# Order of the SP queue's token-tile loads and late expert-weight loads at the start of the routed phase

A Trainium2 kernel in raw Bass, reviewed for correctness before it was run.

## The reference

~~~python
import numpy as np
import jax
import jax.numpy as jnp
def _softmax(x, axis=-1):
    return jax.nn.softmax(x, axis=axis)
def _gelu(x):
    return jax.nn.gelu(x, approximate=True)
def _silu(x):
    return jax.nn.silu(x)
def _sigmoid(x):
    return jax.nn.sigmoid(x)
def _layernorm(x, axis=-1, eps=1e-05):
    m = jnp.mean(x, axis=axis, keepdims=True)
    v = jnp.var(x, axis=axis, keepdims=True)
    return (x - m) / jnp.sqrt(v + eps)
def _scatter_add(tgt, idx, src, axis=0):
    return tgt.at[idx].add(src)
def _segment_sum(src, seg, n):
    return jax.ops.segment_sum(src, seg, n)
kernel_name = 'mk_xattn_ffn_d1_seqx_r4_1a9166'
def setup_inputs(seed: int=0):
    np.random.seed(seed)
    _w = jnp.asarray
    def _rec_inputs():
        import jax
        import jax.numpy as jnp
        _rk = jax.random.key(seed)
        x = -0.0002928 + 1 * jax.random.normal(jax.random.fold_in(_rk, 1), (16, 100, 256), jnp.float32)
        _lenS = 100 - jax.random.randint(jax.random.fold_in(_rk, 7), (16,), 0, max(1, 100 // 4) + 1, jnp.int32)
        _lenS2 = 361 - jax.random.randint(jax.random.fold_in(_rk, 8), (16,), 0, max(1, 361 // 4) + 1, jnp.int32)
        _ctx_768P = jax.random.normal(jax.random.fold_in(_rk, 11), (16, 16, 192), jnp.float32)
        _ctx_768c = jax.random.dirichlet(jax.random.fold_in(_rk, 511), 0.3 * jnp.ones((16,), jnp.float32), (16, 361))
        _ctx_768t = jnp.einsum('bsk,bkd->bsd', _ctx_768c, _ctx_768P)
        _ctx_768t = _ctx_768t * jax.lax.rsqrt(jnp.mean(jnp.square(_ctx_768t)) + 1e-12) * 0.953939
        ctx_768 = 2.09791e-05 + 1.00001 * (_ctx_768t + 0.3 * jax.random.normal(jax.random.fold_in(_rk, 611), (16, 361, 192), jnp.float32))
        return (x, ctx_768)
    x, ctx_768 = _rec_inputs()
    def _L0_xattn_setup():
        import jax, jax.numpy as jnp
        import numpy as np
        B, LQ, LKV = (2, 512, 512)
        C, CTX, H, DK = (256, 192, 16, 64)
        SCALE = DK ** (-0.5)
        key = jax.random.key(seed)
        kx, ky, kq, kkv, kp, kb = jax.random.split(key, 6)
        return {'x': jax.random.normal(kx, (B, LQ, C), dtype=jnp.float32), 'y': jax.random.normal(ky, (B, LKV, CTX), dtype=jnp.float32), 'Wq': jax.random.normal(kq, (C, H * DK), dtype=jnp.float32) * C ** (-0.5), 'Wkv': jax.random.normal(kkv, (CTX, 2 * H * DK), dtype=jnp.float32) * CTX ** (-0.5), 'Wproj': jax.random.normal(kp, (H * DK, C), dtype=jnp.float32) * (H * DK) ** (-0.5), 'bproj': jax.random.normal(kb, (C,), dtype=jnp.float32) * 0.01}
    _L0_xattn_all = _L0_xattn_setup()
    _L0_xattn_in = {k: v for k, v in _L0_xattn_all.items() if k in ('Wq', 'Wkv', 'Wproj', 'bproj')}
    del _L0_xattn_all
    def _L0_ffn_setup():
        import jax, jax.numpy as jnp
        import numpy as np
        B, T, C, I, E = (4, 512, 256, 704, 7)
        def _swiglu(h, w1, w2, w3):
            return jax.nn.silu(h @ w1.T) * (h @ w3.T) @ w2.T
        key = jax.random.key(seed)
        ks = jax.random.split(key, 9)
        sc_c = 1.0 / np.sqrt(C)
        sc_i = 1.0 / np.sqrt(I)
        return {'x': jax.random.normal(ks[0], (B, T, C), jnp.float32), 'router_w': jax.random.normal(ks[1], (E, C), jnp.float32) * sc_c, 'routing_bias': jnp.zeros((E,), jnp.float32), 'sw1': jax.random.normal(ks[2], (I, C), jnp.float32) * sc_c, 'sw2': jax.random.normal(ks[3], (C, I), jnp.float32) * sc_i, 'sw3': jax.random.normal(ks[4], (I, C), jnp.float32) * sc_c, 'ew1': jax.random.normal(ks[5], (E, I, C), jnp.float32) * sc_c, 'ew2': jax.random.normal(ks[6], (E, C, I), jnp.float32) * sc_i, 'ew3': jax.random.normal(ks[7], (E, I, C), jnp.float32) * sc_c}
    _L0_ffn_all = _L0_ffn_setup()
    _L0_ffn_in = {k: v for k, v in _L0_ffn_all.items() if k in ('router_w', 'routing_bias', 'sw1', 'sw2', 'sw3', 'ew1', 'ew2', 'ew3')}
    del _L0_ffn_all
    return {'x': x, 'ctx_768': ctx_768, 'L0_xattn_Wq': _L0_xattn_in['Wq'], 'L0_xattn_Wkv': _L0_xattn_in['Wkv'], 'L0_xattn_Wproj': _L0_xattn_in['Wproj'], 'L0_xattn_bproj': _L0_xattn_in['bproj'], 'L0_ffn_router_w': _L0_ffn_in['router_w'], 'L0_ffn_routing_bias': _L0_ffn_in['routing_bias'], 'L0_ffn_sw1': _L0_ffn_in['sw1'], 'L0_ffn_sw2': _L0_ffn_in['sw2'], 'L0_ffn_sw3': _L0_ffn_in['sw3'], 'L0_ffn_ew1': _L0_ffn_in['ew1'], 'L0_ffn_ew2': _L0_ffn_in['ew2'], 'L0_ffn_ew3': _L0_ffn_in['ew3']}
def reference(x, ctx_768, L0_xattn_Wq, L0_xattn_Wkv, L0_xattn_Wproj, L0_xattn_bproj, L0_ffn_router_w, L0_ffn_routing_bias, L0_ffn_sw1, L0_ffn_sw2, L0_ffn_sw3, L0_ffn_ew1, L0_ffn_ew2, L0_ffn_ew3):
    import jax
    import jax.numpy as jnp
    def _L0_xattn_ref(x, y, Wq, Wkv, Wproj, bproj):
        import jax, jax.numpy as jnp
        import numpy as np
        B, LQ, LKV = (2, 512, 512)
        C, CTX, H, DK = (256, 192, 16, 64)
        SCALE = DK ** (-0.5)
        b, lq, _ = x.shape
        lkv = y.shape[1]
        q = (x @ Wq).reshape(b, lq, H, DK).transpose(0, 2, 1, 3)
        kv = (y @ Wkv).reshape(b, lkv, 2, H, DK).transpose(2, 0, 3, 1, 4)
        k, v = (kv[0], kv[1])
        atten = jax.nn.softmax(jnp.einsum('bhid,bhjd->bhij', q, k) * SCALE, axis=-1)
        res = jnp.einsum('bhij,bhjd->bhid', atten, v)
        res = res.transpose(0, 2, 1, 3).reshape(b, lq, H * DK)
        out = res @ Wproj + bproj
        return out
    def _L0_ffn_ref(x, router_w, routing_bias, sw1, sw2, sw3, ew1, ew2, ew3):
        import jax, jax.numpy as jnp
        import numpy as np
        B, T, C, I, E = (4, 512, 256, 704, 7)
        def _swiglu(h, w1, w2, w3):
            return jax.nn.silu(h @ w1.T) * (h @ w3.T) @ w2.T
        b, t, c = x.shape
        shared_out = _swiglu(x, sw1, sw2, sw3)
        logits = jnp.clip(x @ router_w.T + routing_bias, -50.0, 50.0)
        probs = jax.nn.sigmoid(logits)
        num_switched = 1
        topk_probs, topk_idx = jax.lax.top_k(probs, num_switched)
        topk_probs = jnp.clip(topk_probs, 1e-08, 1.0 - 1e-08)
        xf = x.reshape(-1, c)
        sel = topk_idx.reshape(-1)
        p = topk_probs.reshape(-1)
        switched = jnp.zeros_like(xf)
        n_experts = ew1.shape[0]
        for e in range(n_experts):
            y = _swiglu(xf, ew1[e], ew2[e], ew3[e])
            w = jnp.where(sel == e, p, 0.0)
            switched = switched + w[:, None] * y
        switched = switched.reshape(b, t, c)
        total_weight = 0.5 + topk_probs.sum(axis=-1)
        total_weight = jnp.clip(total_weight[..., None] + 1e-08, 0.5, 2.0)
        return 0.5 / total_weight * shared_out + switched / total_weight
    x = x + _L0_xattn_ref(_layernorm(x, axis=-1), ctx_768, L0_xattn_Wq, L0_xattn_Wkv, L0_xattn_Wproj, L0_xattn_bproj)
    x = x + _L0_ffn_ref(_layernorm(x, axis=-1), L0_ffn_router_w, L0_ffn_routing_bias, L0_ffn_sw1, L0_ffn_sw2, L0_ffn_sw3, L0_ffn_ew1, L0_ffn_ew2, L0_ffn_ew3)
    return x
_drawn_inputs = setup_inputs
def setup_inputs(seed=0):
    import zlib
    import numpy as np
    out = dict(_drawn_inputs(seed))
    spreads = {'L0_ffn_routing_bias': (0.0, 0.1)}
    factors = {}
    for name, (base, spread) in spreads.items():
        noise = np.random.default_rng([zlib.crc32(name.encode()), seed]).standard_normal(out[name].shape)
        drawn = base * np.exp(spread * noise) if base else spread * noise
        out[name] = jnp.asarray(drawn.astype(out[name].dtype))
    for name, factor in factors.items():
        out[name] = (out[name] * factor).astype(out[name].dtype)
    return out
~~~

## The kernel before

This version passed the check below.

Parts that the change does not touch are left out, as marked.

~~~python
from contextlib import ExitStack
import numpy as np
import concourse.bass as bass
from concourse import mybir
F32 = mybir.dt.float32
F32R = mybir.dt.float32r
U32 = mybir.dt.uint32
I32 = mybir.dt.int32
ACT = mybir.ActivationFunctionType
ALU = mybir.AluOpType
AX = mybir.AxisListType
B, LQ, C = 16, 100, 256
LKV, CTX = 361, 192
H, DK = 16, 64
HD = H * DK
PAIRS = H // 2
STEPS = B * PAIRS
PER = 2 * PAIRS
CC = C // 128
LKE = LKV + 1
NKT = 3
KT = -(-LKV // NKT)
LKA = LKE + 2
SCALE = float(DK) ** -0.5
EPS = 1e-5
VU = 2 * NKT
HALF = HD // 2
GROUPS = ((0, 4), (4, B))
V_BANKS = (7, 0, 1)
KQ_BANKS = (6, 4, 2, 3)
Q_AT = 384
WARM_UP = 11
E, I = 7, 704
IC = 6
IM = (IC - 1) * 128
IR = I - IM
T = 128
NT = (B * LQ + E * (T - 1)) // T
NT_MIN = (B * LQ + T - 1) // T
ROUNDS = (NT + 1) // 2
ROUNDS_MIN = (NT_MIN - 1) // 2
NTX = 2 * ROUNDS + 2
W13 = 2 * I
WROW = CC * W13 + IC * C
XW = C + 2
CHB = 4
CHN = CHB * LQ
CHUNKS = B // CHB
SATURATED = 16.64
EARLY = 3
WITH_WEIGHTS = E - 2
WS_PARTS = 4
SKIP = 8192.0
PARTS = dict(tri=LQ, ones=LQ, desc=E, jt=NT_MIN, before=E * E, upto=E * E, tidx=NTX, ids=B)
CN = sum(PARTS.values())
def const_slice(cst, name):
    at = 0
    for k, n in PARTS.items():
        if k == name:
            return cst[:, at:at + n]
        at += n
def constants():
# ... lines 63 to 67 left out
    full |= dict(tri=q[:, None] < q[None, :], ones=np.ones((LQ, LQ)), ids=q[:, None] + LQ * np.arange(B)[None, :] + 1)
    return np.concatenate([full[k].astype(np.float32) for k in PARTS], axis=1)
def build(nc, x, ylay, wq, wkv, wproj, bproj, eye, router, rbias, experts, consts, out):
    xs_dram = nc.dram_tensor("xs_dram", (NTX * T, XW), F32, kind="Internal").ap()
    with ExitStack() as ctx:
        def sb(name, shape, dt=F32):
            return ctx.enter_context(nc.sbuf_tensor(name, shape, dt))
        def sem(name):
            return ctx.enter_context(nc.semaphore(name))
        def sb_twice(name, shape, later):
            with ExitStack() as first:
                t = first.enter_context(nc.sbuf_tensor(name, shape, F32))
            t_later = ctx.enter_context(nc.sbuf_tensor(later, [128, CC * W13], F32R))
            ctx.enter_context(nc.sbuf_tensor(later + "_rest", [128, int(np.prod(shape[1:])) - CC * W13], F32))
            return t, t_later
        ident = sb("ident", [128, 128])
        x_sb, w_up_lo1 = sb_twice("x_sb", [LQ, B, C], "w_up_lo1")
# ... lines 85 to 99 left out
        def sb(name, shape, dt=F32):
            taken.append(int(np.prod(shape[1:])))
            return attention.enter_context(nc.sbuf_tensor(name, shape, dt))
# ... lines 103 to 133 left out
        def sb(name, shape, dt=F32):
            return shared.enter_context(nc.sbuf_tensor(name, shape, dt))
        sb("early_experts", [128, EARLY, WROW])
        x_hi = sb("x_hi", [128, CC, CHN], F32R)
        x_lo = sb("x_lo", [128, CC, CHN], F32R)
# ... lines 139 to 143 left out
        def sb(name, shape, dt=F32):
            return ctx.enter_context(nc.sbuf_tensor(name, shape, dt))
        w_ex = sb("w_ex", [128, E, WROW])
        shapes = dict(key=[LQ, B, E], onehot=[LQ, B, E], cum=[LQ, 2, B, E], cmp=[LQ, E, max(NT_MIN, E, NTX)], tmp=[LQ, B, E])
        with ExitStack() as first:
            key, onehot, cum, cmp, tmp = (first.enter_context(nc.sbuf_tensor(n, shape, F32)) for n, shape in shapes.items())
# ... lines 150 to 171 left out
        ps = ctx.enter_context(nc.psum_tensor("ps", [128, 8, 512], F32))
        ps_s, ps_t = ps[:, 0:2, :], ps[:, 2:4, :]
        ps_o, ps_y, ps_kq, ps_v = (ps[:, i, :] for i in range(4, 8))
        ld_id, ld_bp, ld_wq, ld_wp, ld_router, ld_wsh, ld_wex, ld_late, pads_ready, zero_ready, zero_done = (sem(n) for n in (
            "ld_id", "ld_bp", "ld_wq", "ld_wp", "ld_router", "ld_wsh", "ld_wex", "ld_late", "pads_ready", "zero_ready", "zero_done"))
        w_rounded, w_split, wp_hi_ready, wp_ready, wsh_hi_ready, wsh_ready = (sem(n) for n in (
            "w_rounded", "w_split", "wp_hi_ready", "wp_ready", "wsh_hi_ready", "wsh_ready"))
# ... lines 179 to 196 left out
        x_hi_ready, x_split, gu_in_psum, silu_ready, h_raw_ready, h_hi_ready, h_ready, down_ready, xacc_ready, base_stored = (sem(n) for n in (
            "x_hi_ready", "x_split", "gu_in_psum", "silu_ready", "h_raw_ready", "h_hi_ready", "h_ready", "down_ready", "xacc_ready", "base_stored"))
        xsT_in_psum, xsT_ready, rgu_in_psum, rsilu_ready, rh_ready, rhT_in_psum, rhT_ready, ry_in_psum, idx_ready, ry_ready = (sem(n) for n in (
            "xsT_in_psum", "xsT_ready", "rgu_in_psum", "rsilu_ready", "rh_ready", "rhT_in_psum", "rhT_ready", "ry_in_psum", "idx_ready", "ry_ready"))
        rw_hi_ready, rw_split, rw_split_last, xsT_hi_ready = (sem(n) for n in ("rw_hi_ready", "rw_split", "rw_split_last", "xsT_hi_ready"))
        ld_x = [sem(f"ld_x{i}") for i in range(4)]
        ld_wkv = [sem("ld_wk"), sem("ld_wv")]
        y_loaded, xs_loaded, y_added = ([sem(f"{n}{i}") for i in range(2)] for n in ("y_loaded", "xs_loaded", "y_added"))
        def tiles_in_use(eng):
            eng.wait_ge(tiles_known, 1)
            return eng.value_load(tiles_used[0:1, 0:1], min_val=NT_MIN, max_val=NT)
        def expert_of(eng, t):
            return eng.value_load(tile_ex[0:1, bass.ds(t, 1)], min_val=0, max_val=E - 1)
        def wait_late(eng, e):
            with eng.If(e > EARLY - 1):
                eng.wait_ge(ld_late, 16 * (E - EARLY))
        def up_part(e, k):
            return w_ex[:, bass.ds(e, 1), k * W13:(k + 1) * W13].rearrange("p o n -> p (o n)")
        def past(t, n):
            return not isinstance(t, int) or t > n
        def each_tile(eng, step, used):
            for t in range(3):
                step(t, t % 2)
            with eng.Fori(1, ROUNDS_MIN) as i:
                step(i * 2 + 1, 1)
                step(i * 2 + 2, 0)
            with eng.Fori(ROUNDS_MIN, ROUNDS) as i:
                for t, par in ((i * 2 + 1, 1), (i * 2 + 2, 0)):
                    with eng.If(used > t):
                        step(t, par)
                    with eng.If(used == t):
                        step(t, par, last=True)
        def each_chunk(eng, chunk, before_last=None):
            chunk(0, True)
            with eng.Fori(1, CHUNKS - 1) as c:
                chunk(c, True)
            if before_last:
                before_last()
            chunk(CHUNKS - 1, False)
        block = ctx.enter_context(nc.Block())
        def each_step(eng, step, after=None):
            for u in range(PER):
                step(0, u)
            with eng.Fori(1, B // 2 - 1) as it:
                for u in range(PER):
                    step(it, u)
            for u in range(PER + 3):
                step(B // 2 - 1, u)
                if after:
                    after(B // 2 - 1, u)
        def static(it):
            return isinstance(it, int)
        def steps_left(it, u, lag=0):
            return not static(it) or 0 <= it * PER + u - lag < STEPS
        @block.sync
        def _(sp):
            sp.dma_start(w_raw[:, 1], wkv[:, 1]).then_inc(ld_wkv[1], 16)
            sp.dma_start(w_raw[:, 0], wkv[:, 0]).then_inc(ld_wkv[0], 16)
            sp.dma_start(ident[:], eye).then_inc(ld_id, 16)
            sp.dma_start(wq_sb[:], wq.rearrange("(k p) n -> p k n", p=128)).then_inc(ld_wq, 16)
            for i in range(1, 4):
                sp.dma_start(x_sb[:, 4 * i:4 * i + 4, :], x.rearrange("b q c -> q b c")[:, 4 * i:4 * i + 4, :]).then_inc(ld_x[i], 16)
            sp.dma_start(y_raw[:, 1], ylay[:, 1]).then_inc(y_loaded[1], 16)
            sp.dma_start(bp_sb[:], bproj.partition_broadcast(LQ)).then_inc(ld_bp, 16)
            sp.dma_start(wp_raw[:], wproj.rearrange("(g p) n -> p g n", p=128)).then_inc(ld_wp, 16)
            sp.dma_start(router_sb[:], router.rearrange("(k p) e -> p k e", p=128)).then_inc(ld_router, 16)
            sp.dma_start(rb_sb[:], rbias.partition_broadcast(LQ)).then_inc(ld_router, 16)
            sp.dma_start(cst[:], consts).then_inc(ld_router, 16)
            sp.wait_ge(w_split, 3)
            sp.dma_start(w_sh[:], experts[0]).then_inc(ld_wsh, 16)
            sp.wait_ge(zero_ready, 1)
            sp.dma_start(xs_dram.rearrange("(t p) c -> p t c", p=T), zeros[:].unsqueeze(1).broadcast_to([T, NTX, XW])).then_inc(zero_done, 16)
            def load_y(b, par):
                sp.wait_ge(y_split, b - 1)
                sp.dma_start(y_raw[:, par], ylay[:, bass.ds(b, 1)].rearrange("p a k l -> p (a k) l")).then_inc(y_loaded[par], 16)
            with sp.Fori(1, B // 2) as it:
                for par in range(2):
                    load_y(2 * it + par, par)
            sp.wait_ge(x1_ready, B)
            for e in range(EARLY):
                sp.dma_start(w_ex[:, e, :], experts[e + 1]).then_inc(ld_wex, 16)
            def store_base(c):
                sp.wait_ge(xacc_ready, c * CHB + CHB)
                sp.dma_start(out.rearrange("b q c -> q b c")[:, bass.ds(c * CHB, CHB), :], x_sb[:, bass.ds(c * CHB, CHB), :]).then_inc(base_stored, 16)
            def load_tile(t, par):
                sp.dma_start(xs[:, par, :], xs_dram[bass.ds(t * T, T), :]).then_inc(xs_loaded[par], 16)
            def load_next(t, par, last=False):
                if last:
                    return
                if past(t, 1):
                    sp.wait_ge(xsT_ready, t)
                    load_tile(t + 1, 1 - par)
                if not past(t, 2):
                    for e in range(EARLY + t, EARLY + t + 1 if t < 2 else E):
                        sp.dma_start(w_ex[:, e, :], experts[e + 1]).then_inc(ld_late, 16)
            for c in range(CHUNKS):
                store_base(c)
                if c == 1:
                    sp.wait_ge(xs_written, 16 * B)
                    for t in range(2):
                        load_tile(t, t)
                if c == 2:
                    sp.wait_ge(xsT_ready, 1)
                    load_tile(2, 0)
            each_tile(sp, load_next, tiles_in_use(sp))
        @block.gpsimd
        def _(pool):
            pool.memset(one[:], 1.0)
            pool.memset(probs[:, :, :, LKV:LKA], 0.0).then_inc(pads_ready, 1)
            pool.memset(zeros[:], 0.0).then_inc(zero_ready, 1)
            pool.wait_ge(zero_ready, 1)
            def split_y_part(i, b, par):
                if i == 0:
                    pool.wait_ge(y_loaded[par], 8 * (b - par) + 16)
                    pool.tensor_tensor(ya_hi[:, par, :], y_raw[:, par, 0, :], one[:].broadcast_to([128, LKA]), ALU.mult)
                if i == 1:
                    pool.tensor_tensor(yb_hl[:, par, :], y_raw[:, par, 1, :], one[:].broadcast_to([128, LKA]), ALU.mult).then_inc(y_step, 1)
                if i == 2:
                    pool.wait_ge(y_step, 2 * b + 1)
                    pool.tensor_tensor(ya_lo[:, par, :], y_raw[:, par, 0, :], ya_hi[:, par, :].bitcast(F32), ALU.subtract).then_inc(y_step, 1)
                if i == 3:
                    pool.wait_ge(y_step, 2 * b + 2)
                    pool.tensor_tensor(yb_hl[64:128, par, :], y_raw[64:128, par, 1, :], yb_hl[64:128, par, :].bitcast(F32), ALU.subtract).then_inc(y_split, 1)
                    pool.wait_ge(y_split, b + 1)
            def split_y(b, par):
                for i in range(4):
                    split_y_part(i, b, par)
            def deviations(i):
                lo, hi = GROUPS[i]
                pool.wait_ge(aggr_ready, 2 * i + 2)
                pool.tensor_tensor(rstd[:, lo:hi], rstd[:, lo:hi], expo[:, lo:hi], ALU.pow).then_inc(rstd_ready, 1)
            split_y(0, 0)
            deviations(0)
            split_y(1, 1)
            pool.wait_ge(ld_bp, 16)
            def row_of(b):
                return x_sb[:, bass.ds(b, 1), :].rearrange("p o c -> p (o c)")
            def split_q(n1, g):
                pair = slice(2 * g, 2 * g + 2)
                pool.wait_ge(kq_hi_ready, n1)
                pool.tensor_tensor(q_hi[:, pair, :], q_raw[:, g % 2], one[:].unsqueeze(2).broadcast_to([128, 2, LQ]), ALU.mult).then_inc(q_hi_ready, 1)
                pool.wait_ge(q_hi_ready, n1)
                pool.tensor_tensor(q_lo[:, pair, :], q_raw[:, g % 2], q_hi[:, pair, :].bitcast(F32), ALU.subtract).then_inc(q_ready, 1)
            for g in range(PAIRS - 1):
                split_q(g + 1, g)
            def step(it, u):
                n, buf = it * PER + u, u % 2
                b = it * 2 + u // PAIRS
                if not (static(it) and n > STEPS - PAIRS):
                    split_q(n + PAIRS, (u - 1) % PAIRS)
                if steps_left(it, u):
                    pool.wait_ge(rinv_ready, n + 1)
                    pool.tensor_tensor(probs[:, buf, :, 0:LKV], probs[:, buf, :, 0:LKV], rinv[:, buf, :].unsqueeze(2).broadcast_to([LQ, 2, LKV]), ALU.mult).then_inc(p_ready, 1)
                if 1 <= u % PAIRS < 5 and not (static(b) and b + 2 >= B):
                    if u % PAIRS == 1:
                        pool.wait_ge(kq_in_psum, PAIRS * b + PAIRS)
# ... lines 353 to 358 left out
                if static(it) and it == 0 and u == 8:
                    deviations(1)
                if u % PAIRS == 5 and not (static(b) and b == 0):
                    pool.wait_ge(var1, b)
                    pool.tensor_tensor(rstd[:, bass.ds(b - 1, 1)], rstd[:, bass.ds(b - 1, 1)], expo[:, 0:1], ALU.pow).then_inc(rstd_ready, 1)
# ... lines 364 to 378 left out
            def add_tile(t):
                pool.wait_ge(ry_ready, t + 1)
                pool.indirect_dma_start(out=out.rearrange("b q c -> (b q) c"), out_offset=bass.IndirectOffsetOnAxis(ap=idx[:, t % 2:t % 2 + 1], axis=0),
                                        in_=y_out[:, t % 2, :], in_offset=None, bounds_check=B * LQ - 1, oob_is_err=False,
                                        compute_op=ALU.add).then_inc(y_added[t % 2], 16)
            def split_up(t):
                e = expert_of(pool, t)
                cols = slice((CC - 1) * W13, CC * W13)
                pool.wait_ge(rw_hi_ready, CC * t + CC)
                pool.tensor_tensor(w_up_lo[t % 2][:, cols], up_part(e, CC - 1), w_up_hi[t % 2][:, cols].bitcast(F32), ALU.subtract).then_inc(rw_split_last, 1)
            pool.wait_ge(xs_written, 16 * B)
            used = tiles_in_use(pool)
            split_up(0)
            pool.wait_ge(base_stored, 16 * CHUNKS)
# ... lines 393 to 398 left out
            for t in range(NT_MIN, NT + 1):
                if t < NT:
                    with pool.If(used > t):
                        split_up(t + 1)
                with pool.If(used > t - 1):
                    add_tile(t - 1)
                    pool.wait_ge(y_added[(t - 1) % 2], 16 * ((t - 1) // 2 + 1))
        @block.tensor
        def _(pe):
# ... lines 408 to 446 left out
            def transpose_x(i):
                for k in range(CC):
                    last = pe.transpose(ps_v[:, (2 * k + i) * LQ:(2 * k + i + 1) * LQ], xn[:, i, k * 128:(k + 1) * 128], ident[:LQ, :LQ])
                return last
            def route():
                for k in range(CC):
                    last = pe.matmul(ps_v[:LQ, 0:E], x1T[:, k, :], router_sb[:, k, :], start=k == 0, stop=k == CC - 1)
                last.then_inc(logits_in_psum, 1)
            def step(it, u):
                n, buf, g = it * PER + u, u % 2, u % PAIRS
                b, par = it * 2 + u // PAIRS, (u // PAIRS) % 2
                more = not static(it) or b + 1 < B
                if steps_left(it, u):
                    if past(n, 0):
                        pe.wait_ge(exp_done, n)
                    if not more or not past(n, 0):
                        pe.wait_ge(kq_lo_ready, n + 1)
                    pe.wait_ge(q_ready, n + 1)
# ... lines 465 to 468 left out
                if steps_left(it, u, 2):
                    gv, pv = (u - 2) % PAIRS, ((u - 2) // PAIRS) % 2
                    pe.wait_ge(pT_ready, n - 1)
                    if not (static(it) and n < 3):
                        pe.wait_ge(o_ready, n - 2)
                    if static(it) and n == 2:
# ... lines 475 to 491 left out
                if steps_left(it, u, 1):
# ... lines 493 to 496 left out
                    last.then_inc(pT_in_psum, 1)
                if g == 0 and not (static(b) and b < 2):
                    pe.wait_ge(xnT_ready, b + 2)
                    if static(b) and b == B:
                        pe.wait_ge(ld_router, 48)
                    route()
                if more and 1 <= g < 1 + VU:
                    pe.wait_ge(v_ready, VU * (b + 1) + g - 1)
                    if g == 1 and not (static(b) and b < 2):
                        pe.wait_ge(logit_ready, b - 1)
                    project_v(g - 1, 1 - par)
                if g == PAIRS - 1:
                    if more:
                        pe.wait_ge(v_ready, VU * (b + 2))
                    else:
                        pe.wait_ge(logit_ready, b - 1)
                    if not (static(b) and b + 2 >= B):
                        pe.wait_ge(xn_ready, b + 3)
                        last = transpose_x(0)
                    if not (static(b) and b == 0):
                        pe.wait_ge(x1n_ready, b)
                        last = transpose_x(1)
# ... lines 519 to 525 left out
            def shared_up(c, m):
                i = c * IC + m
                if m == 0:
                    pe.wait_ge(x_split, c + 1)
                if past(i, 1):
                    pe.wait_ge(h_raw_ready, i - 1)
                bank = 2 * (m % 2)
                for side in range(1 if m == IC - 1 else 2):
                    lo = 2 * IM if m == IC - 1 else side * IM + m * 128
                    parts = [(w, xx, k) for w, xx in ((w_lo_row, x_hi), (w_hi_row, x_lo), (w_hi_row, x_hi)) for k in range(CC)]
                    for j, (w, xx, k) in enumerate(parts):
                        last = pe.matmul(ps[:, bank + side, 0:CHN], w[:, k * W13 + lo:k * W13 + lo + 128], xx[:, k, :], start=j == 0, stop=j == len(parts) - 1)
                last.then_inc(gu_in_psum, 1)
            def after(it, u):
# ... lines 540 to 550 left out
            def shared_down(c):
                for j in range(CHB):
                    if past(c, 0) or j > 1:
                        pe.wait_ge(xacc_ready, c * CHB + j - 1)
                    parts = [(h, w, m) for m in range(IC) for h, w in ((h_lo, w_hi_row), (h_hi, w_lo_row), (h_hi, w_hi_row))]
                    for i, (h, w, m) in enumerate(parts):
                        rows = 128 if m < IC - 1 else IR
                        if j == 0 and i % 3 == 0:
                            pe.wait_ge(h_ready, c * IC + m + 1)
# ... lines 560 to 562 left out
            def shared_chunk(c, more):
                first = not past(c, 0)
                for m in range(3 if first else 0, IC):
                    if first and m == 4:
                        pe.wait_ge(onehot_ready, 1)
# ... lines 568 to 578 left out
            each_chunk(pe, shared_chunk, lambda: transpose_tile(0, 0))
            used = tiles_in_use(pe)
            pe.wait_ge(ld_wex, 16 * EARLY)
            pe.wait_ge(xacc_ready, B)
            def routed(t, par, last=False):
                if not last:
                    transpose_tile(t + 1, 1 - par)
                    if past(t, 0):
                        pe.wait_ge(rh_ready, t)
                    pe.wait_ge(xsT_ready, t + 1)
                    for lo in range(0, W13, 512):
                        n = min(512, W13 - lo)
                        parts = [(xx, w, k) for xx, w in ((xsT_hi, w_up_lo), (xsT_lo, w_up_hi), (xsT_hi, w_up_hi)) for k in range(CC)]
                        for i, (xx, w, k) in enumerate(parts):
                            if lo == 0 and i < CC:
                                pe.wait_ge((rw_split, rw_split_last)[k], t + 1)
                            mm = pe.matmul(ps[:, lo // 512, lo % 512:lo % 512 + n], xx[:, par, k, :], w[par][:, k * W13 + lo:k * W13 + lo + n], start=i == 0, stop=i == len(parts) - 1)
                    mm.then_inc(rgu_in_psum, 1)
                if past(t, 0):
                    e = expert_of(pe, t - 1)
                    wait_late(pe, e)
                    pe.wait_ge(rhT_ready, t)
                    if past(t, 1):
                        pe.wait_ge(ry_ready, t - 1)
                    for m in range(IC):
                        rows = 128 if m < IC - 1 else IR
                        mm = pe.matmul(ps[:, 5, 0:C], hT_rt[1 - par][:rows, m, :],
                                       w_ex[:rows, bass.ds(e, 1), CC * W13 + m * C:CC * W13 + (m + 1) * C].rearrange("p o n -> p (o n)"), start=m == 0, stop=m == IC - 1)
                    mm.then_inc(ry_in_psum, 1)
                if not last:
                    pe.wait_ge(rh_ready, t + 1)
                    for m in range(IC):
                        cols = 128 if m < IC - 1 else IR
                        mm = pe.transpose(ps[:cols, 3 + m // 4, (m % 4) * T:(m % 4 + 1) * T], h_rt[:, m * 128:m * 128 + cols], ident[:])
                    mm.then_inc(rhT_in_psum, 1)
            each_tile(pe, routed, used)
        @block.scalar
        def _(act):
# ... lines 617 to 624 left out
            def kq_hi(n1, g, acc=ps_kq):
                act.wait_ge(kq_in_psum, n1)
                for h in range(2):
                    act.activation(kT[0:64, 2 * g + h, :], acc[64 * h:64 * h + 64, 0:LKE], ACT.Copy)
                if not (isinstance(n1, int) and n1 < 3):
                    act.wait_ge(q_ready, n1 - 2)
                for h in range(2):
# ... lines 632 to 643 left out
            def copy_xT(i, b):
                x_t = ps_v[:, 0:4 * LQ].rearrange("p (k i q) -> p k i q", k=CC, i=2)[:, :, i, :]
                if i == 1:
                    act.activation(x1T[:], x_t, ACT.Copy)
                return act.activation(xnT[:, :, bass.ds(b * LQ, LQ)], x_t, ACT.Copy)
            def step(it, u):
                n, buf, g = it * PER + u, u % 2, u % PAIRS
                b, par = it * 2 + u // PAIRS, (u // PAIRS) % 2
                more = not static(it) or b + 1 < B
                if steps_left(it, u):
                    act.wait_ge(nmax_ready, n + 1)
# ... lines 655 to 674 left out
                if g == PAIRS - 1:
                    act.wait_ge(xt_ready, b + 3)
                    if not (static(b) and b + 2 >= B):
                        last = copy_xT(0, b + 2)
                    if not (static(b) and b == 0):
                        last = copy_xT(1, b - 1)
                    last.then_inc(xnT_ready, 1)
# ... lines 682 to 687 left out
            def shared_h(c, m):
                i = c * IC + m
                rows = 128 if m < IC - 1 else IR
                act.wait_ge(gu_in_psum, i + 1)
                if past(i, 0):
                    act.wait_ge(h_raw_ready, i)
                act.activation(silu_c[:rows], ps[:rows, 2 * (m % 2), 0:CHN], ACT.Silu).then_inc(silu_ready, 1)
# ... lines 695 to 703 left out
            def shared_chunk(c, more):
                for m in range(0 if past(c, 0) else 3, IC):
                    shared_h(c, m)
                if more:
# ... lines 708 to 711 left out
            def split_first():
                act.wait_ge(tiles_known, 1)
                act.wait_ge(ld_wex, 16 * EARLY)
                e = expert_of(act, 0)
                with act.If(e < EARLY):
                    split_up(e, 0)
            each_chunk(act, shared_chunk, split_first)
            used = tiles_in_use(act)
            ps_flat = ps[:].rearrange("p k n -> p (k n)")
            def routed(t, par, last=False):
                if past(t, 0):
                    act.wait_ge(rhT_in_psum, t)
                    hT_ps = ps_flat[:, 3 * 512:3 * 512 + IC * T].rearrange("p (m q) -> p m q", m=IC)
                    act.activation(hT_rt[1 - par][:, 0:IC - 1, :], hT_ps[:, 0:IC - 1, :], ACT.Copy)
                    act.activation(hT_rt[1 - par][:IR, IC - 1, :], hT_ps[:IR, IC - 1, :], ACT.Copy).then_inc(rhT_ready, 1)
                if last:
                    return
                if past(t, 0):
                    act.wait_ge(rgu_in_psum, t)
                else:
                    e = expert_of(act, 0)
                    with act.If(e > EARLY - 1):
                        act.wait_ge(ld_late, 16 * (E - EARLY))
                        split_up(e, 0)
                e = expert_of(act, t + 1)
                wait_late(act, e)
                split_up(e, 1 - par)
                act.wait_ge(rgu_in_psum, t + 1)
                if past(t, 0):
                    act.wait_ge(rh_ready, t)
                act.activation(silu[:, 0:IM], ps_flat[:, 0:IM], ACT.Silu)
                act.activation(silu[:, IM:I], ps_flat[:, 2 * IM:2 * IM + IR], ACT.Silu).then_inc(rsilu_ready, 1)
            each_tile(act, routed, used)
        @block.vector
        def _(dve):
            dve.memset(expo[:], -0.5)
            for half in range(2):
                cols = slice(512 * half, 512 * half + 512)
                dve.wait_ge(w_rounded, half + 1)
                dve.tensor_tensor(w_lo[:, 1, :, cols], w_raw[:, 1, :, cols], w_hi[:, 1, :, cols].bitcast(F32), ALU.subtract).then_inc(w_split, 1)
            def moments(lo, hi):
                for b in range(lo, hi):
                    last = dve.bn_stats(stats[:, b, :], x_sb[:, b, :])
                last.then_inc(stat_ready, 1)
            def variance(i):
                lo, hi = GROUPS[i]
                for b in range(lo, hi):
                    last = dve.bn_aggr(mv[:, b, :], stats[:, b, :])
                last.then_inc(aggr_ready, 1)
                dve.wait_ge(aggr_ready, 2 * i + 1)
                dve.tensor_scalar(rstd[:, lo:hi], mv[:, lo:hi, 1], EPS, None, ALU.add).then_inc(aggr_ready, 1)
            def row_of(b):
                return x_sb[:, bass.ds(b, 1), :].rearrange("p o c -> p (o c)")
            def normalise(b, i, ready):
                mean = mv[:, bass.ds(b, 1), 0:1].rearrange("p o s -> p (o s)")
# ... lines 767 to 796 left out
            def step(it, u):
                n, buf, g = it * PER + u, u % 2, u % PAIRS
                b = it * 2 + u // PAIRS
                if steps_left(it, u):
                    dve.wait_ge(scores_ready, n + 1)
                    dve.tensor_reduce(nmax[:, buf, :], ps_s[:LQ, :, 0:LKV], AX.X, ALU.max, negate=True).then_inc(nmax_ready, 1)
                if past(n, 0) and not (static(it) and n > STEPS - PAIRS):
                    kq_lo(n + PAIRS, (u - 1) % PAIRS)
                if steps_left(it, u):
                    dve.wait_ge(exp_done, n + 1)
                    dve.reciprocal(rinv[:, buf, :], rsum[:, buf, :]).then_inc(rinv_ready, 1)
                bo = b - 1
                if not (static(b) and b == 0):
                    if g == 3:
                        dve.wait_ge(x1_ready, b)
# ... lines 812 to 816 left out
                if steps_left(it, u, 2):
# ... lines 818 to 821 left out
                    last.then_inc(o_ready, 1)
                if not (static(b) and b == 0):
                    if g == 2:
                        dve.wait_ge(proj_ready, b)
# ... lines 826 to 848 left out
                if g == 6:
                    if static(it) and b == 1:
                        dve.wait_ge(rstd_ready, 3)
                    if not (static(b) and b + 2 >= B):
                        dve.wait_ge(xt_ready, b + 2)
                        normalise(b + 2, 0, xn_ready)
                    if not (static(b) and b == 0):
                        dve.wait_ge(rstd_ready, b + 2)
                        dve.wait_ge(xt_ready, b + 2)
                        normalise(bo, 1, x1n_ready)
                if g == 0 and not (static(b) and b < 2):
                    take_logits(b - 2)
            def split_x(c):
                dve.wait_ge(x_hi_ready, c + 1)
                dve.tensor_tensor(x_lo[:], xnT[:, :, bass.ds(c * CHN, CHN)], x_hi[:].bitcast(F32), ALU.subtract).then_inc(x_split, 1)
            def shared_h(c, m):
                i = c * IC + m
                rows = 128 if m < IC - 1 else IR
                up = ps[:, 2 * (m % 2) + 1, 0:CHN] if m < IC - 1 else ps[IR:128, 2 * (m % 2), 0:CHN]
                dve.wait_ge(silu_ready, i + 1)
                dve.tensor_tensor(h_raw[:rows, m % 2], silu_c[:rows], up, ALU.mult).then_inc(h_raw_ready, 1)
# ... lines 870 to 893 left out
            def over_e(v):
                return v.unsqueeze(2).broadcast_to([LQ, B, E])
            def over_b(v):
                return v.unsqueeze(1).broadcast_to([LQ, B, E])
            lmax, ex, kmax, dmax, prob, tw, cs, pos_f = (small[:, i, :] for i in range(8))
            desc = const_slice(cst, "desc")
            def shared_acc(c, more):
                if not past(c, 0):
                    dve.wait_ge(xr_ready, 1)
                for j in range(CHB):
# ... lines 904 to 967 left out
            def tile_in_T(t, par):
# ... lines 969 to 972 left out
                dve.wait_ge(xsT_hi_ready, t + 1)
                dve.tensor_tensor(xsT_lo[:, par, :, :], x_t, xsT_hi[:, par, :, :].bitcast(F32), ALU.subtract).then_inc(xsT_ready, 1)
            def split_up(t, e, par):
                dve.wait_ge(rw_hi_ready, CC * t + 1)
                dve.tensor_tensor(w_up_lo[par][:, 0:W13], up_part(e, 0), w_up_hi[par][:, 0:W13].bitcast(F32), ALU.subtract).then_inc(rw_split, 1)
            with dve.Fori(1, CHUNKS - 1) as c:
                shared_chunk(c, True)
            tile_in_T(0, 0)
            dve.wait_ge(xs_written, 16 * B)
            e = expert_of(dve, 0)
            with dve.If(e < EARLY):
                split_up(0, e, 0)
            shared_chunk(CHUNKS - 1, False)
            ps_flat = ps[:].rearrange("p k n -> p (k n)")
            def finish(t, par):
                o = 1 - par
                dve.wait_ge(ry_in_psum, t)
                if past(t, 2):
                    dve.wait_ge(y_added[o], 8 * (t - 1 - o))
                dve.tensor_scalar(idx_f[:, o, 0:1], meta[:, o, 1:2], 0.0, SKIP, ALU.is_equal, ALU.mult)
                dve.tensor_scalar(y_out[:, o, :], ps[:, 5, 0:C], meta[:, o, 0:1], None, ALU.mult).then_inc(idx_ready, 1)
                dve.wait_ge(idx_ready, t)
                dve.scalar_tensor_tensor(idx[:, o:o + 1], meta[:, o, 1:2], -1.0, idx_f[:, o, 0:1], ALU.add, ALU.add).then_inc(ry_ready, 1)
            def routed(t, par, last=False):
                if last:
                    finish(t, par)
                    return
                tile_in_T(t + 1, 1 - par)
                if not past(t, 0):
                    e = expert_of(dve, 0)
                    with dve.If(e > EARLY - 1):
                        split_up(0, e, 0)
                if past(t, 0):
                    split_up(t + 1, expert_of(dve, t + 1), 1 - par)
                dve.wait_ge(xsT_ready, t + 1)
                if past(t, 1):
                    dve.wait_ge(ry_ready, t - 1)
                dve.tensor_copy(meta[:, par, :], meta_in[:, par, :])
                dve.wait_ge(rsilu_ready, t + 1)
                dve.tensor_tensor(h_rt[:, 0:IM], silu[:, 0:IM], ps_flat[:, IM:2 * IM], ALU.mult)
                dve.tensor_tensor(h_rt[:, IM:I], silu[:, IM:I], ps_flat[:, 2 * IM + IR:W13], ALU.mult).then_inc(rh_ready, 1)
                if past(t, 0):
                    finish(t, par)
                else:
                    dve.wait_ge(base_stored, 16 * CHUNKS)
                    split_up(1, expert_of(dve, 1), 1)
            used = tiles_in_use(dve)
            each_tile(dve, routed, used)
def lay_expert(w1, w2, w3):
    up = np.concatenate([w1[:IM], w3[:IM], w1[IM:], w3[IM:]]).T
    down = np.zeros((IC * 128, C), w2.dtype)
    down[:I] = w2.T
    return np.concatenate([up.reshape(CC, 128, W13).transpose(1, 0, 2).reshape(128, -1),
                           down.reshape(IC, 128, C).transpose(1, 0, 2).reshape(128, -1)], axis=1)
def kernel(**inputs):
    import numpy as _np
    import concourse.bacc as _bacc
    from concourse import mybir as _mybir
    from concourse.bass_utils import run_bass_kernel_spmd as _run
    nc = _bacc.Bacc("TRN2", target_bir_lowering=False, num_devices=1)
    a = {k: _np.asarray(v) for k, v in inputs.items()}
    yT = _np.zeros((CTX, B, LKA), a["ctx_768"].dtype)
    yT[:, :, :LKV] = a["ctx_768"].transpose(2, 0, 1)
    wkv = a["L0_xattn_Wkv"].reshape(CTX, 2, HD)
    arrays = {
# ... lines 1038 to 1043 left out
        "router": a["L0_ffn_router_w"].T, "rbias": a["L0_ffn_routing_bias"],
        "experts": _np.stack([lay_expert(*(a[f"L0_ffn_sw{i}"] for i in (1, 2, 3)))]
                             + [lay_expert(*(a[f"L0_ffn_ew{i}"][e] for i in (1, 2, 3))) for e in range(E)]),
        "consts": constants(),
    }
    arrays = {k: _np.ascontiguousarray(v) for k, v in arrays.items()}
    args = [nc.dram_tensor(k, v.shape, _mybir.dt.from_np(v.dtype), kind="ExternalInput").ap() for k, v in arrays.items()]
    out = nc.dram_tensor("out", (B, LQ, C), F32, kind="ExternalOutput").ap()
# ... lines 1052 to 1055 left out
~~~

## The change

The sync engine's routed-phase program is written out instead of going through `each_tile`, so that the load of token tile 4 can be queued ahead of the weights of experts 5 and 6. That order is chosen when tile 2 belongs to an expert whose weights are already resident. If tile 2 needs a late expert, the old order is kept and the weights go first. All later tile loads keep their waits and parities.

~~~diff
--- before.py
+++ after.py
@@ -279,17 +279,14 @@
                 sp.wait_ge(xacc_ready, c * CHB + CHB)
                 sp.dma_start(out.rearrange("b q c -> q b c")[:, bass.ds(c * CHB, CHB), :], x_sb[:, bass.ds(c * CHB, CHB), :]).then_inc(base_stored, 16)
             def load_tile(t, par):
                 sp.dma_start(xs[:, par, :], xs_dram[bass.ds(t * T, T), :]).then_inc(xs_loaded[par], 16)
-            def load_next(t, par, last=False):
-                if last:
-                    return
-                if past(t, 1):
-                    sp.wait_ge(xsT_ready, t)
-                    load_tile(t + 1, 1 - par)
-                if not past(t, 2):
-                    for e in range(EARLY + t, EARLY + t + 1 if t < 2 else E):
-                        sp.dma_start(w_ex[:, e, :], experts[e + 1]).then_inc(ld_late, 16)
+            def load_next(t, par):
+                sp.wait_ge(xsT_ready, t)
+                load_tile(t + 1, 1 - par)
+            def load_late(lo, hi):
+                for e in range(lo, hi):
+                    sp.dma_start(w_ex[:, e, :], experts[e + 1]).then_inc(ld_late, 16)
             for c in range(CHUNKS):
                 store_base(c)
                 if c == 1:
                     sp.wait_ge(xs_written, 16 * B)
@@ -297,9 +294,26 @@
                         load_tile(t, t)
                 if c == 2:
                     sp.wait_ge(xsT_ready, 1)
                     load_tile(2, 0)
-            each_tile(sp, load_next, tiles_in_use(sp))
+            used = tiles_in_use(sp)
+            load_late(EARLY, EARLY + 2)
+            load_next(2, 0)
+            e = expert_of(sp, 2)
+            with sp.If(e < EARLY):
+                load_next(3, 1)
+                load_late(EARLY + 2, E)
+            with sp.If(e > EARLY - 1):
+                load_late(EARLY + 2, E)
+                load_next(3, 1)
+            load_next(4, 0)
+            with sp.Fori(2, ROUNDS_MIN) as i:
+                load_next(i * 2 + 1, 1)
+                load_next(i * 2 + 2, 0)
+            with sp.Fori(ROUNDS_MIN, ROUNDS) as i:
+                for t, par in ((i * 2 + 1, 1), (i * 2 + 2, 0)):
+                    with sp.If(used > t):
+                        load_next(t, par)
         @block.gpsimd
         def _(pool):
             pool.memset(one[:], 1.0)
             pool.memset(probs[:, :, :, LKV:LKA], 0.0).then_inc(pads_ready, 1)
~~~

## The check

The check is the build for the chip, then a run in the instruction-level simulator with its race detector on. The run must end, and the outputs must be finite and agree with the reference within bounds. The ways it can end:

A. it passes
B. a data race: two accesses to the same memory (SBUF, PSUM or DRAM) that nothing orders, a PSUM bank conflict among them
C. a semaphore race: a wait that different increments can meet, or an increment or clear that is not ordered with a wait and can change what the wait sees
D. deadlock or hang: instructions wait on each other for ever, whether the build finds the cycle, the simulator stops, or the run times out
E. NaN or inf turns up in an output or on the way
F. wrong values: finite, but they differ from the reference by more than the check allows
G. a read of memory that was never written or still holds another tile's data, or an access out of bounds
H. the build refuses the kernel: no space, an operand or instruction that the hardware rules do not allow, or a check of the builder such as low-precision accumulation
I. the chip stops the program with an error

## The review, before the run

Constants first: NT = 2489 // 128 = 19, NT_MIN = 13, ROUNDS = 10, ROUNDS_MIN = 6, EARLY = 3, E = 7.

**Deadlock (largest risk).** In the branch `e < EARLY`, `load_next(3, 1)` waits for `xsT_ready` ≥ 3 before experts 5 and 6 are queued. Every user of a late expert waits for all four loads, `ld_late` ≥ 64. So the third `xsT_ready` must need no late expert.

- That increment is DVE's `tile_in_T(2, 0)`, the first call of `routed(1, 1)`.
- Before it, DVE's `routed(0, 0)` needs `rsilu_ready` 1, `base_stored` 64 and `rw_hi_ready` 3. SP has already issued all four base stores.
- - ACT in `routed(0)` waits on `ld_late` only for the experts of tiles 0 and 1.
- PE's `routed(0)` has no down projection. `transpose_tile(2, 0)` opens its `routed(1)` and needs tile 2, which SP queued at `c == 2`.
- Pool's split for tiles 0 and 1 waits on `rw_hi_ready` from ACT.

So only experts e0 and e1 matter, while the test reads e2. Tiles are packed expert by expert, as NT = (B·LQ + E·(T−1))//T and the `before`/`upto` tables suggest. `tile_ex` should therefore not decrease, and e2 < 3 implies e0, e1 < 3. At least 13 tiles exist, so tile 2 is always real.

In the other branch the order is the old one: experts 3 and 4, tile 3, experts 5 and 6, then the wait for 3. `load_next(4, 0)`, with its wait for 4, follows all weight loads in both branches.

**Counts.**
- `ld_late`: 2 DMAs, then 2 more in exactly one branch (`e < EARLY` and `e > EARLY - 1` are complements), giving 4 × 16 = 64 = `16 * (E - EARLY)`.
- Tile loads: calls with t = 2, 3, 4 load tiles 3, 4, 5 into parities 1, 0, 1. `Fori(2, 6)` covers t = 5..12 and `Fori(6, 10)` covers t = 13..20 under `used > t`. The old program had the same set; its `last` step did nothing on SP.

**Reuse of `xs`.** `load_tile(t + 1)` overwrites the slot of tile t−1 after `xsT_ready` ≥ t, exactly the old condition. Tile 4 now overtakes two weight loads in issue order, but its wait for 3 still orders it after tile 2 was consumed. `xs_loaded[par]` has one load in flight at a time once the earlier tile of that parity has passed `xsT_ready`. The Trainium skill's DMA page warns about two DMAs in flight on one semaphore, and that does not arise here.

**`w_ex` over shared-phase buffers.** Late experts are still loaded only after `store_base(3)`, which waits for `xacc_ready` 16. Experts 5 and 6 also still follow `xsT_ready` ≥ 2, or ≥ 3 in the new branch. No ordering edge got weaker.

**The new read of `tile_ex` on SP.** `tiles_in_use(sp)` waits for `tiles_known`, and SP has also waited for `xs_written`. ACT's `split_first` reads `tile_ex` after that same `tiles_known` wait, so the producer's signal covers the table. Others index it with static ints too.

**Build.** `value_load` and `If` around DMAs were already used on SP, and the `e < EARLY` comparison on ACT and DVE. The `e` inside `load_late` is local to that function, so it does not collide with the register value. `used` is still read before the late loads.

**Numerics, shapes, initialisation.** No arithmetic, operand shape or layout changes. Each consumer of a late expert waits for all 64, so delaying the loads cannot expose unwritten weights.

Least trust goes to the `xsT_ready` ≥ 3 wait ahead of `load_late(EARLY + 2, E)`. It relies on monotone `tile_ex`, whose computation is in omitted lines. The hidden part of `tile_in_T` comes second, but it served the same wait before.

Chances: A 92%, B 2%, C 1%, D 3%, E 0.3%, F 0.5%, G 0.5%, H 0.5%, I 0.2%.

Forecast: A

## The result

The version passed the check.

## Why

**The wait ahead of the weights.** In the `e < EARLY` arm, SP runs `load_next(3, 1)` before `load_late(EARLY + 2, E)`. That call waits for `xsT_ready` ≥ 3, while every user of a late expert waits, itself or through ACT's split, for all four weight loads: `eng.wait_ge(ld_late, 16 * (E - EARLY))`, which is 64. The order is safe only if the third `xsT_ready` needs no late expert.

The third increment comes from `tile_in_T(2, 0)`, the first statement of DVE's `routed(1, 1)`. Before it, DVE must finish `routed(0, 0)`. That needs the splits of tiles 0 and 1, and so ACT's waits on `ld_late` when an expert of those two tiles is late: written out for tile 0, by `wait_late` for tile 1. PE's `routed(0)` has no down projection, since that part is under `past(t, 0)`. PE transposes tile 2 at the top of its `routed(1)`, from data that SP queued at `c == 2`.

Only the experts of tiles 0 and 1 can block SP here, and the test reads tile 2. If `tile_ex` never decreases, tile 2 resident implies tiles 0 and 1 resident, so the test is even stricter than this wait needs.

In the other arm all four weights are queued before the wait for 3. `load_next(4, 0)` follows all four in both arms.

**Slip: no branch.** Had tile 4 always gone first, an input whose tile 0 or 1 needs a late expert would hang. In code order, SP stands at its wait for `xsT_ready` 3, with experts 5 and 6 queued after it. ACT stands at `ld_late` ≥ 64 in `routed(0)`, before the split that DVE needs to reach `tile_in_T(2, 0)`. SP would wait for DVE, DVE for ACT, and ACT for SP's later loads.

**Exactly one arm.** `e < EARLY` and `e > EARLY - 1` are complements over one register value. `ld_late` therefore gets two increments of 16 before the branch and two inside it. For an `e` in an overlap of the two tests experts 5 and 6 would load twice; for an `e` in a gap they would not load at all.

**Tile counts and parities.** The explicit calls with t = 2, 3, 4 load tiles 3, 4, 5 into slots 1, 0, 1. `Fori(2, ROUNDS_MIN)` continues with t = 5 to 12, and `Fori(ROUNDS_MIN, ROUNDS)` covers t = 13 to 20 under `used > t`. This is the set the old `each_tile` gave SP, whose `last` step returned at once. Leaving the loop at `Fori(1, …)` would have loaded tiles 4 and 5 twice and put `xs_loaded` ahead of the data.

**Slot reuse.** `sp.wait_ge(xsT_ready, t)` before `load_tile(t + 1, 1 - par)` is the old condition. Tile 4 passes two weight loads in issue order but still follows the use of tile 2. A wrong parity, such as `load_next(3, 0)`, would have sent tile 4 into slot 1, which holds tile 3, with no wait for the use of tile 3.

**Weights over older buffers.** The late loads still come after `store_base(3)`, with its `xacc_ready` ≥ 16. Experts 5 and 6 still follow `xsT_ready` ≥ 2 or a stronger wait.

**What is not settled.** The code that fills `tile_ex` is left out, so its monotone order is inferred from the tile count and the table names. One execution takes one arm, and which arm the checked input took is not shown. The other arm is not run as far as the evidence shows. No timing is shown, so any gain from the new order is not measured.

## On a chip

The pass shows that the arm taken ran without a fault in the simulator on the checked input; a run on a chip, the other arm and the real speed of the queue are open. By the skill's DMA page, DMAs on one queue are not ordered in completion. The moved loads do not lean on queue order in the code shown: users of late weights wait for the full 64, and tile loads wait for `xsT_ready`.

## The review in hindsight

The forecast was right. The deciding step was tracing what the third `xsT_ready` needs: "So only experts e0 and e1 matter, while the test reads e2." It showed that, if `tile_ex` does not decrease, the new wait ahead of the weight loads cannot be held up by a late expert once the branch is taken.

The counts that follow also hold: 64 on `ld_late` in either arm, and the same set of tile loads as `each_tile` gave.

The review marked the right place for least trust, the monotone `tile_ex`, whose computation is in lines left out. One thin spot remains. It applied the warning about DMAs sharing a semaphore only to `xs_loaded`. `ld_late` does carry several weight DMAs at once, and that is safe because each consumer waits for the full total; the review states that wait under deadlock and under numerics without tying it to the warning.

## What to carry to other kernels

When a change moves a blocking wait ahead of a load on one queue, list everything the awaited increment needs and check that none of it waits for the load now queued behind. When a branch guards the new order, check that its condition implies residency for every tile in that list, and that the two tests are complements so the increments total the same in each arm. When a shared loop helper is unrolled by hand, recount first trip, last trip and parity against the old trips. Where several DMAs in flight share one semaphore, check that every waiter waits for the full total of all of them, because by the skill's DMA page a partial count does not tell which data has landed.
